# Re-slotted job tables for the per-pair pipeline on the Tensor, Scalar, Vector and GpSimd engines, with the expert selection split into two halves

A Trainium2 kernel in raw Bass, reviewed for correctness before it was run.

## The reference

~~~python
import numpy as np
import jax
import jax.numpy as jnp
def _softmax(x, axis=-1):
    return jax.nn.softmax(x, axis=axis)
def _gelu(x):
    return jax.nn.gelu(x, approximate=True)
def _silu(x):
    return jax.nn.silu(x)
def _sigmoid(x):
    return jax.nn.sigmoid(x)
def _layernorm(x, axis=-1, eps=1e-05):
    m = jnp.mean(x, axis=axis, keepdims=True)
    v = jnp.var(x, axis=axis, keepdims=True)
    return (x - m) / jnp.sqrt(v + eps)
def _scatter_add(tgt, idx, src, axis=0):
    return tgt.at[idx].add(src)
def _segment_sum(src, seg, n):
    return jax.ops.segment_sum(src, seg, n)
kernel_name = 'mk_prb_d1_jaxref_r4_5be171'
def setup_inputs(seed: int=0):
    np.random.seed(seed)
    _w = jnp.asarray
    def _L0_attn_setup():
        import jax, jax.numpy as jnp
        import numpy as np
        D_MODEL = 256
        NUM_HEADS = 16
        D_K = D_MODEL // NUM_HEADS
        BATCH, SEQ = (2, 512)
        key = jax.random.key(seed)
        k = jax.random.split(key, 5)
        std = np.sqrt(2.0 / (D_MODEL + D_MODEL)).astype(np.float32)
        return {'x': jax.random.normal(k[0], (BATCH, SEQ, D_MODEL), dtype=jnp.float32), 'WQ': jax.random.normal(k[1], (D_MODEL, D_MODEL), dtype=jnp.float32) * std, 'WK': jax.random.normal(k[2], (D_MODEL, D_MODEL), dtype=jnp.float32) * std, 'WV': jax.random.normal(k[3], (D_MODEL, D_MODEL), dtype=jnp.float32) * std, 'WO': jax.random.normal(k[4], (D_MODEL, D_MODEL), dtype=jnp.float32) * std}
    _L0_attn_in = _L0_attn_setup()
    def _L0_ffn_setup():
        import jax, jax.numpy as jnp
        import numpy as np
        D, H, P, E, K, F = (256, 16, 64, 8, 2, 1024)
        B, S = (2, 512)
        NROT = 32
        BASE = 10000.0
        EPS = 1e-05
        def _ln(x, g, b):
            m = jnp.mean(x, -1, keepdims=True)
            v = jnp.mean(jnp.square(x - m), -1, keepdims=True)
            return (x - m) * jax.lax.rsqrt(v + EPS) * g + b
        def _rope(x):
            xr, xp = (x[..., :NROT], x[..., NROT:])
            half = NROT // 2
            inv = BASE ** (-jnp.arange(half, dtype=jnp.float32) / half)
            ang = jnp.arange(x.shape[2], dtype=jnp.float32)[:, None] * inv[None, :]
            cos, sin = (jnp.cos(ang), jnp.sin(ang))
            x1, x2 = (xr[..., :half], xr[..., half:])
            xr = jnp.concatenate([x1 * cos - x2 * sin, x1 * sin + x2 * cos], -1)
            return jnp.concatenate([xr, xp], -1)
        def _gate(x, Wsel):
            s = jax.nn.sigmoid(jnp.einsum('bsd,hed->bhse', x, Wsel))
            _, idx = jax.lax.top_k(s, K)
            mask = jax.nn.one_hot(idx, E, dtype=s.dtype).sum(-2)
            return s * mask
        def _moe_attn(x, Wq, Wk, Wv, Wo, Wsel_v, Wsel_o):
            q = _rope(jnp.einsum('bsd,hdp->bhsp', x, Wq))
            k = _rope(jnp.einsum('bsd,hdp->bhsp', x, Wk))
            gv = _gate(x, Wsel_v)
            v = jnp.einsum('bsd,bhse,hedp->bhsp', x, gv, Wv)
            att = jax.nn.softmax(jnp.einsum('bhsp,bhtp->bhst', q, k) / np.sqrt(P), axis=-1)
            o = jnp.einsum('bhst,bhtp->bhsp', att, v)
            go = _gate(x, Wsel_o)
            return jnp.einsum('bhsp,bhse,hepd->bsd', o, go, Wo)
        key = jax.random.key(seed)
        ks = jax.random.split(key, 10)
        f = lambda k, sh: jax.random.normal(k, sh, jnp.float32) * 0.02
        return dict(src=jax.random.normal(ks[0], (B, S, D), jnp.float32), Wq=f(ks[1], (H, D, P)), Wk=f(ks[2], (H, D, P)), Wv=f(ks[3], (H, E, D, P)), Wo=f(ks[4], (H, E, P, D)), Wsel_v=f(ks[5], (H, E, D)), Wsel_o=f(ks[6], (H, E, D)), ln1_g=jnp.ones(D, jnp.float32), ln1_b=jnp.zeros(D, jnp.float32), ln2_g=jnp.ones(D, jnp.float32), ln2_b=jnp.zeros(D, jnp.float32), W1=f(ks[7], (D, F)), b1=jnp.zeros(F, jnp.float32), W2=f(ks[8], (F, D)), b2=jnp.zeros(D, jnp.float32))
    _L0_ffn_in = _L0_ffn_setup()
    _d = {'L0_attn_x': _L0_attn_in['x'], 'L0_attn_WQ': _L0_attn_in['WQ'], 'L0_attn_WK': _L0_attn_in['WK'], 'L0_attn_WV': _L0_attn_in['WV'], 'L0_attn_WO': _L0_attn_in['WO'], 'L0_ffn_Wq': _L0_ffn_in['Wq'], 'L0_ffn_Wk': _L0_ffn_in['Wk'], 'L0_ffn_Wv': _L0_ffn_in['Wv'], 'L0_ffn_Wo': _L0_ffn_in['Wo'], 'L0_ffn_Wsel_v': _L0_ffn_in['Wsel_v'], 'L0_ffn_Wsel_o': _L0_ffn_in['Wsel_o'], 'L0_ffn_ln1_g': _L0_ffn_in['ln1_g'], 'L0_ffn_ln1_b': _L0_ffn_in['ln1_b'], 'L0_ffn_ln2_g': _L0_ffn_in['ln2_g'], 'L0_ffn_ln2_b': _L0_ffn_in['ln2_b'], 'L0_ffn_W1': _L0_ffn_in['W1'], 'L0_ffn_b1': _L0_ffn_in['b1'], 'L0_ffn_W2': _L0_ffn_in['W2'], 'L0_ffn_b2': _L0_ffn_in['b2']}
    _x0 = _d['L0_attn_x']
    _d['L0_attn_x'] = jax.random.normal(jax.random.fold_in(jax.random.key(seed), 1), (8, 512, 256), dtype=_x0.dtype)
    del _x0
    return _d
def reference(L0_attn_x, L0_attn_WQ, L0_attn_WK, L0_attn_WV, L0_attn_WO, L0_ffn_Wq, L0_ffn_Wk, L0_ffn_Wv, L0_ffn_Wo, L0_ffn_Wsel_v, L0_ffn_Wsel_o, L0_ffn_ln1_g, L0_ffn_ln1_b, L0_ffn_ln2_g, L0_ffn_ln2_b, L0_ffn_W1, L0_ffn_b1, L0_ffn_W2, L0_ffn_b2):
    def _L0_attn_ref(x, WQ, WK, WV, WO):
        import jax, jax.numpy as jnp
        import numpy as np
        D_MODEL = 256
        NUM_HEADS = 16
        D_K = D_MODEL // NUM_HEADS
        BATCH, SEQ = (2, 512)
        B, S, E = x.shape
        mask = jnp.where(jnp.triu(jnp.ones((S, S), dtype=bool), k=1), -jnp.inf, 0.0).astype(x.dtype)
        def heads(W):
            return (x @ W).reshape(B, S, NUM_HEADS, D_K).transpose(0, 2, 1, 3)
        Q, K, V = (heads(WQ), heads(WK), heads(WV))
        score = jnp.einsum('bhqd,bhkd->bhqk', Q, K) / jnp.sqrt(jnp.asarray(D_K, x.dtype))
        score = score + mask
        score = score - jnp.max(score, axis=-1, keepdims=True)
        score = jnp.exp(score)
        score = score / jnp.sum(score, axis=-1, keepdims=True)
        out = jnp.einsum('bhqk,bhkd->bhqd', score, V)
        out = out.transpose(0, 2, 1, 3).reshape(B, S, E)
        return out @ WO
    def _L0_ffn_ref(src, Wq, Wk, Wv, Wo, Wsel_v, Wsel_o, ln1_g, ln1_b, ln2_g, ln2_b, W1, b1, W2, b2):
        import jax, jax.numpy as jnp
        import numpy as np
        D, H, P, E, K, F = (256, 16, 64, 8, 2, 1024)
        B, S = (2, 512)
        NROT = 32
        BASE = 10000.0
        EPS = 1e-05
        def _ln(x, g, b):
            m = jnp.mean(x, -1, keepdims=True)
            v = jnp.mean(jnp.square(x - m), -1, keepdims=True)
            return (x - m) * jax.lax.rsqrt(v + EPS) * g + b
        def _rope(x):
            xr, xp = (x[..., :NROT], x[..., NROT:])
            half = NROT // 2
            inv = BASE ** (-jnp.arange(half, dtype=jnp.float32) / half)
            ang = jnp.arange(x.shape[2], dtype=jnp.float32)[:, None] * inv[None, :]
            cos, sin = (jnp.cos(ang), jnp.sin(ang))
            x1, x2 = (xr[..., :half], xr[..., half:])
            xr = jnp.concatenate([x1 * cos - x2 * sin, x1 * sin + x2 * cos], -1)
            return jnp.concatenate([xr, xp], -1)
        def _gate(x, Wsel):
            s = jax.nn.sigmoid(jnp.einsum('bsd,hed->bhse', x, Wsel))
            _, idx = jax.lax.top_k(s, K)
            mask = jax.nn.one_hot(idx, E, dtype=s.dtype).sum(-2)
            return s * mask
        def _moe_attn(x, Wq, Wk, Wv, Wo, Wsel_v, Wsel_o):
            q = _rope(jnp.einsum('bsd,hdp->bhsp', x, Wq))
            k = _rope(jnp.einsum('bsd,hdp->bhsp', x, Wk))
            gv = _gate(x, Wsel_v)
            v = jnp.einsum('bsd,bhse,hedp->bhsp', x, gv, Wv)
            att = jax.nn.softmax(jnp.einsum('bhsp,bhtp->bhst', q, k) / np.sqrt(P), axis=-1)
            o = jnp.einsum('bhst,bhtp->bhsp', att, v)
            go = _gate(x, Wsel_o)
            return jnp.einsum('bhsp,bhse,hepd->bsd', o, go, Wo)
        src2 = _moe_attn(src, Wq, Wk, Wv, Wo, Wsel_v, Wsel_o)
        src = src + src2
        src = _ln(src, ln1_g, ln1_b)
        src2 = jax.nn.relu(src @ W1 + b1) @ W2 + b2
        src = src + src2
        return _ln(src, ln2_g, ln2_b)
    x = L0_attn_x
    xn = _layernorm(x, axis=-1)
    x = x + _L0_attn_ref(xn, L0_attn_WQ, L0_attn_WK, L0_attn_WV, L0_attn_WO) + _L0_ffn_ref(xn, L0_ffn_Wq, L0_ffn_Wk, L0_ffn_Wv, L0_ffn_Wo, L0_ffn_Wsel_v, L0_ffn_Wsel_o, L0_ffn_ln1_g, L0_ffn_ln1_b, L0_ffn_ln2_g, L0_ffn_ln2_b, L0_ffn_W1, L0_ffn_b1, L0_ffn_W2, L0_ffn_b2)
    return x
_drawn_inputs = setup_inputs
def setup_inputs(seed=0):
    import zlib
    import numpy as np
    out = dict(_drawn_inputs(seed))
    spreads = {'L0_ffn_ln1_g': (1.0, 0.2),
     'L0_ffn_ln1_b': (0.0, 0.1),
     'L0_ffn_ln2_g': (1.0, 0.2),
     'L0_ffn_ln2_b': (0.0, 0.1),
     'L0_ffn_b1': (0.0, 0.4),
     'L0_ffn_b2': (0.0, 0.1)}
    factors = {'L0_ffn_Wq': 8.0,
     'L0_ffn_Wk': 8.0,
     'L0_ffn_Wv': 8.0,
     'L0_ffn_Wo': 8.0,
     'L0_ffn_Wsel_v': 8.0,
     'L0_ffn_Wsel_o': 8.0}
    for name, (base, spread) in spreads.items():
        noise = np.random.default_rng([zlib.crc32(name.encode()), seed]).standard_normal(out[name].shape)
        drawn = base * np.exp(spread * noise) if base else spread * noise
        out[name] = jnp.asarray(drawn.astype(out[name].dtype))
    for name, factor in factors.items():
        out[name] = (out[name] * factor).astype(out[name].dtype)
    return out
~~~

## The kernel before

This version failed with a data race:

~~~text
RaceCondition: Single-core race (core 0)
READ(pt_e) without proper synchronization with prior op WRITE(pt_e) which is Activation instruction #118, but this READ is only synchronized with Activation instructions through #117.
Prior Instruction I-4335 : ACT Activation wait:S[t_full1]>=R[Activation_tmp_4332] out=[dt.float32@pt_e_set+2048:[[4096, 128], [512, 4], [1, 128]]] in=[dt.float32@bank5_set:[[512, 128], [1, 512]], 0, 1, 0] func=ActivationFunctionType.Copy  update:S[t_free1]++1
Current Instruction I-2580 :  PE Matmult out=[dt.float32@bank6_set+32768:[[512, 64], [1, 512]]] in=[dt.float32@pt_e_set+2048:[[4096, 128], [1, 512]], dt.float32@v_sb_set+64:[[512, 128], [1, 64]]] start_tensor_calc=True stop_tensor_calc=False tile_size=(128, 64) tile_position=(0, 64) 
~~~

Parts that the change does not touch are left out, as marked.

~~~python
from contextlib import ExitStack
import concourse.bass as bass
from concourse import mybir
B, S, D = 8, 512, 256
H = 16
CA = D // H
P, E = 64, 8
F = 1024
NROT = 32
HALF = NROT // 2
EPS = 1e-5
NP = 128
TT = S // NP
KC = D // NP
FC = F // NP
HP = H // 2
NQK = 4 * P
NA = 6 * CA
NG = 4 * E
NPROJ = NQK + NA + NG
STK = 6 * CA
STRIP = 2 * CA
BIG = 1e30
SIG_ONE = 17.4
PAIRS = B * HP
SLOTS = 8
UNITS = 2 * SLOTS
PRO, FIRST, INNER, LAST, TAIL = range(5)
BEHIND = ("R", "AT", "AC", "ON", "U", "UH", "UL", "J", "YA")
AHEAD = ("P", "V", "QK", "ST", "QH", "QL", "SO", "RP", "RS", "PA", "PB", "VN", "SQ", "SK", "EX", "CH")
PE_FILL = [[("P", 0), ("P", 1), ("P", 2), ("P", 3)],
           [("R", 0), ("AT", 0), ("AC", 0)],
           [("V", 0), ("V", 1), ("J", 0)],
           [("V", 2), ("J", 1), ("V", 3)],
           [("V", 4), ("J", 2), ("V", 5)],
           [("J", 3), ("V", 6), ("V", 7), ("QK", 0), ("QK", 1)],
           [("J", 4), ("J", 5)],
           [("ST", 0), ("ST", 1), ("J", 6), ("J", 7)]]
ACT_FILL = [[("P", 0), ("P", 1), ("P", 2), ("P", 3), ("EX", 0)],
            [("AT", 0), ("AC", 0), ("UH", 0), ("UH", 1)],
            [("UH", 2)],
            [("UH", 3)],
            [("UH", 4)],
            [("UH", 5), ("QH", 0), ("QH", 1)],
            [("UH", 6), ("UH", 7)],
            [("SO", 0), ("SO", 1)]]
DVE_FILL = [[],
            [("CH", 0), ("ON", 0), ("U", 0), ("U", 1)],
            [("V", 0), ("V", 1), ("U", 2)],
            [("V", 2), ("U", 3), ("V", 3)],
            [("V", 4), ("U", 4), ("V", 5)],
            [("U", 5), ("V", 6), ("V", 7), ("QL", 0), ("QL", 1)],
            [("U", 6), ("RECIP", 0), ("U", 7)],
            [("YA", 0)]]
POOL_FILL = [[],
             [("RP", 0), ("VC", 0), ("VA", 0), ("UL", 0)],
             [("UL", 1), ("RS", 0), ("PA", 0)],
             [("UL", 2), ("PB", 0)],
             [("UL", 3), ("SQ", 0)],
             [("UL", 4), ("VN", 0), ("SK", 0)],
             [("UL", 5), ("UL", 6)],
             [("RD", 0), ("UL", 7)]]
V_ORDER = [(0, 0), (0, 1), (1, 0), (1, 1), (0, 2), (0, 3), (1, 2), (1, 3)]
def present(kind, job):
    if job[0] in BEHIND:
        return kind in (INNER, LAST, TAIL)
    if job[0] in AHEAD:
        return kind in (PRO, FIRST, INNER)
    return kind in (FIRST, INNER, LAST)
def fill(kind, table, s):
    return [j for j in table[s] if present(kind, j)]
def fills(kind, table):
    jobs = [j for s in range(SLOTS) for j in fill(kind, table, s)]
    return sorted(jobs, key=lambda j: j[0] in ("QK", "ST")) if kind == PRO else jobs
W_JOBS = {k: [j for j in fills(k, PE_FILL) if j[0] in ("AT", "AC", "P", "V", "QK")] for k in range(5)}
NW = len(W_JOBS[INNER])
W_BASE = {PRO: 0, FIRST: len(W_JOBS[PRO]), INNER: len(W_JOBS[PRO]) + len(W_JOBS[FIRST]) - NW}
W_BASE[LAST] = W_BASE[INNER]
W_BASE[TAIL] = W_BASE[LAST] + len(W_JOBS[LAST])
def w_at(kind, it, job):
    i = W_BASE[kind] + W_JOBS[kind].index(job)
    return i % 2, it * (NW // 2) + i // 2, it * NW + i
def t_jobs(kind, bank):
    out = []
    for s in range(SLOTS):
        for j in fill(kind, PE_FILL, s):
            if (j[0] == "R" and bank == 0) or j == ("ST", bank):
                out.append(j)
        if kind in (FIRST, INNER, LAST):
            out.append(("turn", s))
    return out
T_JOBS = {(k, i): t_jobs(k, i) for k in range(5) for i in range(2)}
NT = [len(T_JOBS[INNER, i]) for i in range(2)]
T_BASE = {}
for i in range(2):
    T_BASE[PRO, i] = 0
    T_BASE[FIRST, i] = len(T_JOBS[PRO, i])
    T_BASE[INNER, i] = T_BASE[LAST, i] = T_BASE[FIRST, i] + len(T_JOBS[FIRST, i]) - NT[i]
    T_BASE[TAIL, i] = T_BASE[LAST, i] + len(T_JOBS[LAST, i])
def t_at(kind, it, bank, job):
    return it * NT[bank] + T_BASE[kind, bank] + T_JOBS[kind, bank].index(job)
def build(nc, x, wqk, wv, wo, w_out, w1, w2, b1, rows, ident, ident_h, mask, rope, rank, out):
    f32, bf16, f32r = mybir.dt.float32, mybir.dt.bfloat16, mybir.dt.float32r
    ALU, ACT, AX = mybir.AluOpType, mybir.ActivationFunctionType, mybir.AxisListType
    x_v = x.rearrange("b (t p) d -> b p t d", p=NP)
    out_v = out.rearrange("b (t p) d -> b p t d", p=NP)
    xs_d = nc.dram_tensor("xs_d", (B, 2, NP, S * KC), f32).ap()
    go_d = nc.dram_tensor("go_d", (PAIRS, 2, E, S), f32).ap()
    a_d = nc.dram_tensor("a_d", (B, 2, HP, 2, STRIP, S), f32).ap()
    rden_d = nc.dram_tensor("rden_d", (B, H, S), f32).ap()
    with ExitStack() as ctx:
        def sb(name, shape, dt=f32):
            return ctx.enter_context(nc.sbuf_tensor(name, shape, dt))
        def sem(name):
            return ctx.enter_context(nc.semaphore(name))
# ... lines 116 to 136 left out
        go = sb("go", [NP, E, S])
        raw = sb("raw", [NP, TT, NPROJ])
        rot = sb("rot", [NP, 4, TT, 4, HALF])
        part = sb("part", [NP, 4, TT, 3, CA], bf16)
# ... lines 141 to 172 left out
        def rows_view(ap):
            return ap.rearrange("q a (c n) -> q (a c) n", n=D)
        x_sb = [rows_view(pc8[:, 2 * i:2 * i + 2]) for i in range(2)]
        xn = [rows_view(pc8[:, 4 + 2 * i:6 + 2 * i]) for i in range(2)]
        x_high = [(q_h[:], k_h[:]), (u_h[:, 0], u_h[:, 1])]
        x_low = [(q_l[:], k_l[:]), (u_l[:, 0], u_l[:, 1])]
        level, one, two, odds = (vm[:, i // 2, i % 2 * (S // 2):i % 2 * (S // 2) + TT * NG].rearrange("q (t n) -> q t n", t=TT) for i in range(4))
        w1_sb = go[:, 0:4].rearrange("q (k a) s -> q k (a s)", k=KC)
        w2_sb = go[:, 4:8].rearrange("q a (c n) -> q (a c) n", n=D)
# ... lines 182 to 188 left out
        rden_b = oo
        rows_sb = raw[:].rearrange("q t n -> q (t n)")[:, 0:5 * D].rearrange("q (r n) -> q r n", n=D)
        w_out_sb = vm[:, 0].rearrange("q (k n) -> q k n", k=KC)
        fin = st[:, 0].rearrange("q (t n) -> q t n", t=TT)
        den_all, rden_all = st[:, 1].rearrange("q (g s) -> q g s", g=2), st[:, 0, 0:S]
        bank = [ctx.enter_context(nc.psum_tensor(f"bank{i}", [NP, S], f32)) for i in range(8)]
# ... lines 195 to 217 left out
        x_in = [sem("x_in0"), sem("x_in1")]
        odds_ready = sem("odds_ready")
        choose_step = sem("choose_step")
        go_ready = sem("go_ready")
        go_stored = sem("go_stored")
        go_in = [sem("go_in0"), sem("go_in1")]
        w_full = sem("w_full")
        w_free = [sem("w_free0"), sem("w_free1")]
        t_full = [sem("t_full0"), sem("t_full1")]
        t_free = [sem("t_free0"), sem("t_free1")]
# ... lines 228 to 261 left out
        def s1T_at(b):
            return max(0, 2 * b - 1)
        def wo_at(b):
            return 2 * b + 2 if b < B - 1 else 2 * b + 1
        block = ctx.enter_context(nc.Block())
        @block.sync
        def _(sp):
            for dst, src in ((ident_sb[:], ident), (ident_hb[:], ident_h), (mask_sb[:], mask), (rope_sb[:], rope),
                             (rank_sb[:], rank), (b1_sb[:], b1)):
                sp.dma_start(dst, src).then_inc(consts_in, 16)
            def load_wq(p):
                sp.dma_start(wq_st[:], wqk[bass.ds(p, 1)].rearrange("o q c -> (o q) c")).then_inc(wq_in, 16)
# ... lines 274 to 297 left out
            for i in range(2):
                sp.wait_ge(xs_out[i], 64 * B // 2)
            def load_x(b, half):
                sp.dma_start(xx.bitcast(f32)[:, half].rearrange("q l k c -> q (l k c)"), xs_d[bass.ds(b, 1), half].rearrange("o q c -> (o q) c")).then_inc(x_in[half], 16)
            def store_go(n):
                sp.wait_ge(go_ready, n + 1)
                for a in range(4):
                    sp.dma_start(go_d[bass.ds(n, 1)].rearrange("o j e (u v a c) -> (o v) (j e) u a c", u=2, v=2, a=4)[:, :, :, a, :],
                                 go_turned[a * 32:(a + 1) * 32, :].rearrange("q (u c) -> q u c", u=2)).then_inc(go_stored, 16)
            def load_go(n, half):
                es = slice(half * E // 2, (half + 1) * E // 2)
                sp.wait_ge(go_stored, n * 64 + 64)
                for j in range(2):
                    sp.dma_start(go[j * P:(j + 1) * P, es, :], go_d[bass.ds(n, 1), j, es, :].to_broadcast([P, E // 2, S])).then_inc(go_in[half], 16)
            def store_a(p, b, kind, it):
                at, prior, _ = w_at(kind, it, ("AC", 0))
                sp.wait_ge(w_free[at], prior + 1)
                for g in range(2):
                    sp.dma_start(a_d[bass.ds(b, 1), g, bass.ds(p, 1)].rearrange("o r j c s -> (o r j c) s"), a_out[2 * g * STRIP:2 * (g + 1) * STRIP, :]).then_inc(a_stored, 16)
            def v_full(kind, it, i):
                sp.wait_ge(w_full, w_at(kind, it, ("V", i))[2] + 1)
            def body(p, b, kind, before=None, after=None, weights=False, more=False):
                it = p * B + b
                if weights:
# ... lines 322 to 405 left out
        def _(pool):
# ... lines 407 to 410 left out
            pool.wait_ge(zeroed, 3)
            def halves(high, low, src, zeros, step, done):
                nc.gpsimd.tensor_tensor(high, src, zeros, ALU.add).then_inc(wsplit_step, 1)
                pool.wait_ge(wsplit_step, step)
                nc.gpsimd.tensor_tensor(low, src, high.bitcast(f32), ALU.subtract).then_inc(done, 1)
            def split_wq(p):
# ... lines 417 to 436 left out
            for b in range(B):
                split_x(b)
                if b in early:
                    early[b]()
            def body(kind, it, p=None, wv_next=False, wo_now=False):
                n = it + 1 if kind != PRO else 0
                def step(k):
                    pool.wait_ge(pool_step, n * 5 + k)
                def proj_done():
                    for t in (TT - 2, TT - 1):
                        at, prior, _ = w_at(kind, it, ("P", t))
                        pool.wait_ge(w_free[at], prior + 1)
                src = raw[:, :, NQK:NQK + 4 * CA].rearrange("q t (g c) -> q g t c", g=4)
                zeros = zero_hb[:, 0:4 * TT * CA].rearrange("q (g t c) -> q g t c", g=4, t=TT)
# ... lines 451 to 456 left out
                def do(job):
                    name, e = job
                    if name == "VC":
                        if kind != FIRST:
                            pool.wait_ge(w_full, w_at(kind, it, ("AT", 0))[2] + 1)
                        pool.wait_ge(v_ready, it * 8 + 8)
                        nc.gpsimd.tensor_tensor(v_sb[:].rearrange("q t j c -> q (t j c)"), v_next[:].rearrange("q t j c -> q (t j c)"), zero_hb[:], ALU.add).then_inc(vc_ready, 1)
                    elif name == "VA":
                        if kind != FIRST:
                            pool.wait_ge(w_full, w_at(kind, it, ("AC", 0))[2] + 1)
                        pool.wait_ge(stack_ready, it + 1)
                        nc.gpsimd.tensor_tensor(va[:, :, :, 0:CA], va_next[:], zero_hb[:, 0:TT * 2 * CA].rearrange("q (t j c) -> q t j c", t=TT, j=2), ALU.add).then_inc(vc_ready, 1)
                    elif name == "UL":
                        of = it - 1 if kind != TAIL else it
                        pool.wait_ge(uh_done, of * E + e + 1)
                        nc.gpsimd.tensor_tensor(u_l[:, e % 2], uf[:, e % 2], u_h.bitcast(f32)[:, e % 2], ALU.subtract).then_inc(ul_done, 1)
                    elif name == "RD":
# ... lines 474 to 476 left out
                        nc.gpsimd.tensor_tensor(rden_w[:].rearrange("q t j c -> q (t j) c"), rden[:].rearrange("q t j -> q (t j)").unsqueeze(2).to_broadcast([NP, TT * 2, P]),
                                                zero_hb[:].rearrange("q (t c) -> q t c", c=P), ALU.add).then_inc(rden_wide, 1)
                    elif name == "RP":
                        proj_done()
# ... lines 481 to 484 left out
                        nc.gpsimd.tensor_tensor(rot[:, 2], a, sin, ALU.mult)
                        nc.gpsimd.tensor_tensor(rot[:, 3], c, cos, ALU.mult).then_inc(pool_step, 1)
                    elif name == "RS":
                        step(1)
                        nc.gpsimd.tensor_tensor(a, rot[:, 0], rot[:, 1], ALU.subtract)
                        nc.gpsimd.tensor_tensor(c, rot[:, 2], rot[:, 3], ALU.add).then_inc(rope_ready, 1)
                    elif name == "PA":
                        nc.gpsimd.tensor_tensor(part[:, :, :, 0, :], src, zeros, ALU.add).then_inc(pool_step, 1)
                        step(2)
                        nc.gpsimd.tensor_tensor(rest, src, part[:, :, :, 0, :], ALU.subtract).then_inc(pool_step, 1)
                    elif name == "PB":
                        step(3)
                        nc.gpsimd.tensor_tensor(part[:, :, :, 1, :], rest, zeros, ALU.add).then_inc(pool_step, 1)
                        step(4)
                        nc.gpsimd.tensor_tensor(part[:, :, :, 2, :], rest, part[:, :, :, 1, :], ALU.subtract).then_inc(pool_step, 1)
# ... lines 500 to 522 left out
                if wv_next:
                    for j in range(2):
                        pool.wait_ge(w_full, w_at(kind, it, ("V", 5 + 2 * j))[2] + 1)
                        split_wv(p + 1, j)
            body(PRO, 0)
# ... lines 528 to 544 left out
            for b in range(B):
                pool.wait_ge(acc_ready, b + 1)
                nc.gpsimd.tensor_tensor(acc, acc, rows_sb[:, 2:3, :].to_broadcast([NP, TT, D]), ALU.mult).then_inc(fin_step, 1)
                pool.wait_ge(fin_step, 2 * b + 1)
                nc.gpsimd.tensor_tensor(acc, acc, rows_sb[:, 3:4, :].to_broadcast([NP, TT, D]), ALU.add).then_inc(fin_step, 1)
                pool.wait_ge(fin_step, 2 * b + 2)
                pool.wait_ge(resid_ready, b + 1)
                if b > 0:
                    pool.wait_ge(out_stored, 16 * b)
                else:
                    pool.wait_ge(rden_out, 16)
                nc.gpsimd.tensor_tensor(fin, acc, x_c[b % 2], ALU.add).then_inc(fin_ready, 1)
        @block.tensor
        def _(pe):
# ... lines 559 to 596 left out
            def body(kind, it):
                n = it + 1 if kind != PRO else 0
                of = it if kind == TAIL else it - 1
                def w_bank(job):
                    at, prior, _ = w_at(kind, it, job)
                    if kind != PRO or W_JOBS[PRO].index(job) > 1:
                        pe.wait_ge(w_free[at], prior)
                    return wbank[at]
                def t_bank(i, job):
# ... lines 606 to 705 left out
                def heads_ready():
                    for i in range(2):
                        at, prior, _ = w_at(kind, it, ("QK", i))
                        pe.wait_ge(w_free[at], prior + 1)
                    pe.wait_ge(qk_high, 2 * n + 2)
                def stack_turned():
                    for i in range(2):
                        if kind == FIRST:
                            pe.wait_ge(t_free[i], t_at(PRO, 0, i, ("ST", i)) + 1)
                        elif kind == INNER or kind == LAST:
                            pe.wait_ge(t_free[i], t_at(INNER, it, i, ("ST", i)) + 1 - NT[i])
                if kind in (PRO, TAIL):
                    for job in fills(kind, PE_FILL):
# ... lines 719 to 723 left out
                for s in range(SLOTS):
# ... lines 725 to 728 left out
                    elif kind != LAST:
                        heads_ready()
                        scores(0, n)
                    for job in fill(kind, PE_FILL, s):
                        do(job)
                    turn(s)
# ... lines 735 to 742 left out
            for i in range(2):
                at, prior, _ = w_at(TAIL, PAIRS - 1, (("AT", "AC")[i], 0))
                pe.wait_ge(w_free[at], prior + 1)
            for i in range(2):
                pe.wait_ge(t_free[i], t_at(LAST, PAIRS - 1, i, ("turn", 7)) + 1)
            pe.wait_ge(t_free[0], t_at(TAIL, PAIRS - 1, 0, ("R", 0)) + 1)
            def c_bank(name, at):
                if at > 0:
                    pe.wait_ge(c_free[name], at)
                return cbank[name]
            def turn_y(b):
                for i in range(2):
# ... lines 755 to 766 left out
            def hidden(b, f):
# ... lines 768 to 773 left out
                mm.then_inc(c_full[f"f{f % 2}"], 1)
            def rows_of(name, at, lhs, w, chunks):
                for i in range(2):
                    o = c_bank(f"{name}{i}", at)
                    for t in (2 * i, 2 * i + 1):
                        for k in range(chunks):
# ... lines 780 to 797 left out
        def _(act):
# ... lines 799 to 823 left out
            def body(kind, it):
                n = it + 1 if kind != PRO else 0
                of = it if kind == TAIL else it - 1
                def turned(s):
                    qt = s // 2
                    m = TT if s % 2 == 0 else qt + 1
                    dst = pt_e if s % 2 == 0 else pt_c
                    for j in range(2):
                        act.wait_ge(t_full[j], t_at(kind, it, j, ("turn", s)) + 1)
                        nc.scalar.activation(dst[:, j, 0:m, qt * NP:(qt + 1) * NP], tbank[j][:, 0:m * NP].rearrange("q (c m) -> q c m", m=NP),
                                             ACT.Copy).then_inc(t_free[j], 1)
                def w_filled(job):
                    at, prior, total = w_at(kind, it, job)
                    act.wait_ge(w_full, total + 1)
                    return wbank[at], w_free[at]
                def do(job):
                    name, i = job
                    if name == "P":
                        o, free = w_filled(job)
                        if i == 0 and kind != PRO:
                            act.wait_ge(stack_ready, n)
                            act.wait_ge(go_ready, n)
                        nc.scalar.activation(raw[:, i, :], o[:, 0:NPROJ], ACT.Copy).then_inc(free, 1)
                    elif name == "EX":
                        for t in range(TT):
                            at, prior, _ = w_at(kind, it, ("P", t))
                            act.wait_ge(w_free[at], prior + 1)
                        if kind != PRO:
                            act.wait_ge(go_ready, n)
                        nc.scalar.activation(odds, raw[:, :, NQK + NA:], ACT.Exp, scale=-1.0).then_inc(odds_ready, 1)
                    elif name == "QH":
                        o, _ = w_filled(("QK", i))
                        nc.scalar.activation((q_h, k_h)[i][:], o[:], ACT.Copy, scale=(P ** -0.5, 1.0)[i]).then_inc(qk_high, 1)
                    elif name == "SO":
                        act.wait_ge(t_full[i], t_at(kind, it, i, ("ST", i)) + 1)
                        nc.scalar.activation(stackT[:, 2 * i:2 * i + 2, :], tbank[i].bitcast(bf16)[0:STK, :].rearrange("q (g s) -> q g s", g=2),
                                             ACT.Copy, scale=(CA ** -0.5, 1.0)[i]).then_inc(t_free[i], 1)
                    elif name == "AT":
                        o, free = w_filled(job)
                        nc.scalar.activation(oo[:, 0], o[:], ACT.Copy).then_inc(free, 1)
                    elif name == "AC":
                        o, free = w_filled(job)
                        act.wait_ge(a_stored, 32 * of + 16)
                        nc.scalar.activation(a_out[:], o[:], ACT.Copy).then_inc(free, 1)
                    else:
                        act.wait_ge(u_ready, of * E + i + 1)
                        act.wait_ge(o_done, of * E + i - 1) if kind == TAIL or i > 1 else None
                        nc.scalar.activation(u_h[:, i % 2], uf[:, i % 2], ACT.Copy).then_inc(uh_done, 1)
                if kind in (PRO, TAIL):
                    for job in fills(kind, ACT_FILL):
                        do(job)
                    if kind == PRO:
                        exps(0, 0)
                    return
                for s in range(SLOTS):
                    if s < SLOTS - 1:
                        exps(s + 1, it)
                    elif kind != LAST:
                        exps(0, n)
                    for job in fill(kind, ACT_FILL, s):
                        do(job)
                    turned(s)
# ... lines 886 to 909 left out
        def _(dve):
# ... lines 911 to 914 left out
            def made(ins):
# ... lines 916 to 918 left out
                dve.wait_ge(norm_step, nb)
            def normalize(dst, src, n):
                for t in range(TT):
                    last = nc.vector.bn_stats(stats[:, t, :], src(t))
                made(last)
                for t in range(TT):
                    last = nc.vector.bn_aggr(mv[:, t, :], stats[:, t, :])
                made(last)
                nc.vector.tensor_scalar(var[:], mv[:, :, 1], EPS, None, ALU.add).then_inc(var_ready, 1)
                dve.wait_ge(root_ready, n + 1)
                made(nc.vector.reciprocal(rstd[:], root[:]))
                made(nc.vector.tensor_tensor(root[:], var[:], rstd[:], ALU.mult))
                made(nc.vector.tensor_tensor(root[:], root[:], rstd[:], ALU.mult))
                made(nc.vector.tensor_scalar(root[:], root[:], -0.5, 1.5, ALU.mult, ALU.add))
                made(nc.vector.tensor_tensor(rstd[:], rstd[:], root[:], ALU.mult))
                for t in range(TT):
                    last = nc.vector.tensor_scalar(dst[:, t, :], src(t), mv[:, t, 0:1], rstd[:, t:t + 1], ALU.subtract, ALU.mult)
                return last
            def norm_in(b):
                dve.wait_ge(xa_in[b % 2], 16 * (b // 2) + 16)
                if b > 1:
                    dve.wait_ge(a_full[b % 2 * KC + 1], b // 2)
                normalize(xn[b % 2], lambda t: x_sb[b % 2][:, t, :], b).then_inc(xn_ready, 1)
            for b in range(B):
                norm_in(b)
            CHOOSE = 17
            n_c = 0
            def row_max(s, n):
                w = S if s % 2 == 0 else (s // 2 + 1) * NP
                for j in range(2):
                    dve.wait_ge(s_full, n * UNITS + 2 * s + j + 1)
                    nc.vector.tensor_reduce(nmax[:, 2 * s + j:2 * s + j + 1], sbank[j][:, 0:w], AX.X, ALU.max, negate=True).then_inc(nmax_ready, 1)
            def body(kind, it):
                n = it + 1 if kind != PRO else 0
                of = it if kind == TAIL else it - 1
                def w_filled(job):
                    at, prior, total = w_at(kind, it, job)
                    dve.wait_ge(w_full, total + 1)
                    return wbank[at], w_free[at], prior + 1
                def v_gate(i):
                    j, t = V_ORDER[i]
                    o, free, count = w_filled(("V", i))
                    if i == 0:
                        if kind != PRO:
                            dve.wait_ge(vc_ready, 2 * n)
                    g = gv[:, t, j:j + 1, :].to_broadcast([NP, P, E])
                    m = vm[:, i % 2].rearrange("q (c e) -> q c e", e=E)
                    nc.vector.tensor_tensor(m, o[:].rearrange("q (c e) -> q c e", e=E), g, ALU.mult).then_inc(free, 1)
                    dve.wait_ge(free, count)
                    nc.vector.tensor_reduce(v_next[:, t, j, :], m, AX.X, ALU.add).then_inc(v_ready, 1)
                def choose():
                    nonlocal n_c
                    n_c = 0
                    def step(ins):
                        nonlocal n_c
                        n_c += 1
                        ins.then_inc(choose_step, 1)
                        dve.wait_ge(choose_step, n * CHOOSE + n_c)
                    def groups(ap):
                        return ap.rearrange("q t (g e) -> q t g e", e=E)
                    for t in (TT - 2, TT - 1):
                        at, prior, _ = w_at(kind, it, ("P", t))
                        dve.wait_ge(w_free[at], prior + 1)
                    top = best[:].rearrange("q (t g) -> q t g", t=TT)
                    top_b = top.unsqueeze(3).to_broadcast([NP, TT, 4, E])
                    rank_b = rank_sb[:, None, None, :].to_broadcast([NP, TT, 4, E])
                    step(nc.vector.tensor_scalar(level, raw[:, :, NQK + NA:], SIG_ONE, None, ALU.min))
                    for dst in (one, two):
                        step(nc.vector.tensor_reduce(top, groups(level), AX.X, ALU.max))
                        step(nc.vector.tensor_tensor(groups(dst), groups(level), top_b, ALU.is_equal))
                        step(nc.vector.tensor_tensor(groups(dst), groups(dst), rank_b, ALU.mult))
                        step(nc.vector.tensor_reduce(top, groups(dst), AX.X, ALU.max))
                        step(nc.vector.tensor_tensor(groups(dst), groups(dst), top_b, ALU.is_equal))
                        if dst is one:
                            step(nc.vector.scalar_tensor_tensor(level, one, -BIG, level, ALU.mult, ALU.add))
                    step(nc.vector.tensor_tensor(one, one, two, ALU.add))
                    dve.wait_ge(odds_ready, n + 1)
                    step(nc.vector.tensor_scalar(odds, odds, 1.0, None, ALU.add))
                    step(nc.vector.reciprocal(odds, odds))
                    step(nc.vector.tensor_tensor(gv[:].rearrange("q t j e -> q t (j e)"), odds[:, :, 0:2 * E], one[:, :, 0:2 * E], ALU.mult))
                    step(nc.vector.tensor_tensor(go_rows[:].rearrange("q (t n) -> q t n", t=TT), odds[:, :, 2 * E:], one[:, :, 2 * E:], ALU.mult))
                    if kind != PRO:
                        dve.wait_ge(go_stored, 64 * n)
                    nc.vector.transpose(go_turned[:], go_rows[:]).then_inc(go_ready, 1)
                    assert n_c == CHOOSE, n_c
                def do(job):
                    name, i = job
                    if name == "V":
                        v_gate(i)
                    elif name == "CH":
                        choose()
                    elif name == "QL":
                        o, free, _ = w_filled(("QK", i))
                        dve.wait_ge(qk_high, 2 * n + i + 1)
                        if i == 0:
                            last = nc.vector.scalar_tensor_tensor(q_l[:], o[:], P ** -0.5, q_h.bitcast(f32)[:], ALU.mult, ALU.subtract)
                        else:
                            last = nc.vector.tensor_tensor(k_l[:], o[:], k_h.bitcast(f32)[:], ALU.subtract)
                        last.then_inc(free, 1)
                    elif name == "RECIP":
                        dve.wait_ge(exp_done, it * UNITS + 14)
                        if kind != FIRST:
                            dve.wait_ge(rden_wide, it)
                        nc.vector.reciprocal(rden[:].rearrange("q t j -> q (t j)"), den[:].rearrange("q t j -> q (t j)")).then_inc(rden_ready, 1)
                    elif name == "ON":
                        _, free, count = w_filled(("AT", 0))
                        dve.wait_ge(free, count)
                        r = t_at(kind, it, 0, ("R", 0)) + 1
                        dve.wait_ge(t_full[0], r)
                        nc.vector.tensor_tensor(oo[:, 1], oo[:, 0], tbank[0][:], ALU.mult).then_inc(t_free[0], 1)
                        dve.wait_ge(t_free[0], r)
                    elif name == "U":
                        if i % 4 == 0:
                            dve.wait_ge(go_in[i // 4], 32 * of + 32)
                        if i > 1 or kind == TAIL:
                            dve.wait_ge(ul_done, of * E + i - 1)
                        nc.vector.tensor_tensor(uf[:, i % 2], oo[:, 1], go[:, i], ALU.mult).then_inc(u_ready, 1)
                    else:
                        dve.wait_ge(o_done, of * E + E)
                        b = (it + 7) & 7 if kind == INNER else of % B
                        for k in range(KC):
                            y = y_sb[:, bass.ds(b, 1), k, :].rearrange("q o s -> q (o s)")
                            last = nc.vector.tensor_tensor(y, ybank[k][:], y, ALU.add)
                        last.then_inc(y_free, 1)
                if kind in (PRO, TAIL):
                    for job in fills(kind, DVE_FILL):
                        do(job)
                    if kind == PRO:
                        row_max(0, 0)
                    return
                for s in range(SLOTS):
                    if s < SLOTS - 1:
                        row_max(s + 1, it)
                    elif kind != LAST:
                        row_max(0, n)
                    for job in fill(kind, DVE_FILL, s):
                        do(job)
            body(PRO, 0)
# ... lines 1057 to 1061 left out
            def row(i):
                return rows_sb[:, i:i + 1, :].to_broadcast([NP, TT, D])
            def first_norm(b, n):
                for i in range(2):
# ... lines 1066 to 1070 left out
                for i in range(2):
                    nc.vector.memset(primer[:, 3 + i:4 + i], 0.0).then_inc(c_free[f"y{i}"], 1)
                made(nc.vector.tensor_tensor(s1[b % 2], s1[b % 2], row(0), ALU.mult))
                nc.vector.tensor_tensor(s1[b % 2], s1[b % 2], row(1), ALU.add).then_inc(s1_ready, 1)
            def with_bias(b):
                dve.wait_ge(s1_ready, b + 1)
                for k in range(KC):
                    dve.wait_ge(c_full[f"w{k}"], s1T_at(b) + 1)
                made(nc.vector.tensor_tensor(s1[b % 2], s1[b % 2], row(4), ALU.add))
            dve.wait_ge(c_in, 32)
            dve.wait_ge(den_in, 32)
            made(nc.vector.tensor_tensor(den_all[:, 0, NP:S], den_all[:, 0, NP:S], den_all[:, 1, NP:S], ALU.add))
            nc.vector.reciprocal(rden_all, den_all[:, 0]).then_inc(rden_made, 1)
            first_norm(0, B)
            for b in range(B):
# ... lines 1086 to 1088 left out
                dve.wait_ge(aT_in, 96 * b + 96)
                made(nc.vector.tensor_tensor(aT[:, :, NP:S], aT[:, :, NP:S], aT_late[:, :, NP:S], ALU.add))
                nc.vector.tensor_tensor(aT[:], aT[:], rden_b[:], ALU.mult).then_inc(aT_ready, 1)
                if b > 0:
                    dve.wait_ge(fin_ready, b)
                for i in range(2):
                    dve.wait_ge(c_full[f"z{i}"], b + 1)
                    made(nc.vector.tensor_tensor(acc[:, 2 * i:2 * i + 2, :], cbank[f"z{i}"][:].rearrange("q (t d) -> q t d", t=2), s1[b % 2][:, 2 * i:2 * i + 2, :], ALU.add))
                    nc.vector.memset(primer[:, 5:6], 0.0).then_inc(c_free[f"z{i}"], 1)
                normalize(acc, lambda t: acc[:, t, :], B + 2 * b + (2 if b + 1 < B else 1)).then_inc(acc_ready, 1)
                dve.wait_ge(xc_in[b % 2], 16 * (b // 2) + 16)
                for i in range(2):
                    dve.wait_ge(c_full[f"w{i}"], wo_at(b) + 1)
                    last = nc.vector.tensor_tensor(x_c[b % 2][:, 2 * i:2 * i + 2, :], cbank[f"w{i}"][:].rearrange("q (t d) -> q t d", t=2), x_c[b % 2][:, 2 * i:2 * i + 2, :], ALU.add)
                    last.then_inc(c_free[f"w{i}"], 1)
                dve.wait_ge(c_free["w1"], wo_at(b) + 1)
                nc.vector.memset(primer[:, 6:7], 0.0).then_inc(resid_ready, 1)
def kernel(**inputs):
# ... lines 1107 to 1112 left out
    def chunks(w):
        return np.ascontiguousarray(w.reshape(-1, NP, w.shape[1]).transpose(1, 0, 2))
    f = "L0_ffn_"
    cols = []
# ... lines 1117 to 1126 left out
    inv = np.float32(10000.0) ** (-np.arange(HALF, dtype=np.float32) / np.float32(HALF))
    ang = np.arange(S, dtype=np.float32)[:, None] * inv[None, :]
    rope = np.stack([np.cos(ang), np.sin(ang)]).astype(np.float32).reshape(2, TT, NP, HALF).transpose(2, 0, 1, 3)
    bf = ml_dtypes.bfloat16
    mask = np.where(np.arange(NP)[None, :] > np.arange(NP)[:, None], -BIG, 0.0).astype(bf)
    rank = np.broadcast_to(np.arange(E, 0, -1, dtype=np.float32), (NP, E))
    arrays = {
# ... lines 1134 to 1140 left out
    args = [nc.dram_tensor("in_" + k, v.shape, mb.dt.from_np(v.dtype), kind="ExternalInput").ap() for k, v in arrays.items()]
    out = nc.dram_tensor("out", (B, S, D), mb.dt.float32, kind="ExternalOutput").ap()
    build(nc, *args, out)
    r = run_bass_kernel_spmd(nc, [{"in_" + k: v for k, v in arrays.items()}], core_ids=[0])
    return r.results[0]["out"]
~~~

## The change

The change reorders the work that fills the eight slots of each head pair. The previous pair's `AT` and `R` now run in slot 0 and `AC` in slot 1, so they read `pt_e` and `pt_c` before `turn(0)` and `turn(1)` refill those buffers. Projections, value gating and output products are spread more evenly over the slots. `choose` is cut into `CH 0` and `CH 1` so that the Vector engine never holds one long block of selection work.

~~~diff
--- before.py
+++ after.py
@@ -27,40 +27,40 @@
 UNITS = 2 * SLOTS
 PRO, FIRST, INNER, LAST, TAIL = range(5)
 BEHIND = ("R", "AT", "AC", "ON", "U", "UH", "UL", "J", "YA")
 AHEAD = ("P", "V", "QK", "ST", "QH", "QL", "SO", "RP", "RS", "PA", "PB", "VN", "SQ", "SK", "EX", "CH")
-PE_FILL = [[("P", 0), ("P", 1), ("P", 2), ("P", 3)],
-           [("R", 0), ("AT", 0), ("AC", 0)],
-           [("V", 0), ("V", 1), ("J", 0)],
-           [("V", 2), ("J", 1), ("V", 3)],
-           [("V", 4), ("J", 2), ("V", 5)],
-           [("J", 3), ("V", 6), ("V", 7), ("QK", 0), ("QK", 1)],
-           [("J", 4), ("J", 5)],
-           [("ST", 0), ("ST", 1), ("J", 6), ("J", 7)]]
-ACT_FILL = [[("P", 0), ("P", 1), ("P", 2), ("P", 3), ("EX", 0)],
-            [("AT", 0), ("AC", 0), ("UH", 0), ("UH", 1)],
+PE_FILL = [[("AT", 0), ("R", 0), ("P", 0)],
+           [("AC", 0), ("P", 1), ("P", 2), ("J", 0), ("P", 3)],
+           [("J", 1), ("J", 2)],
+           [("V", 0), ("J", 3), ("V", 1)],
+           [("V", 2), ("J", 4), ("V", 3)],
+           [("QK", 0), ("QK", 1), ("J", 5), ("V", 4)],
+           [("V", 5), ("J", 6), ("V", 6)],
+           [("V", 7), ("ST", 0), ("ST", 1), ("J", 7)]]
+ACT_FILL = [[("AT", 0), ("P", 0)],
+            [("AC", 0), ("UH", 0), ("P", 1), ("P", 2), ("UH", 1), ("P", 3), ("EX", 0)],
             [("UH", 2)],
             [("UH", 3)],
             [("UH", 4)],
-            [("UH", 5), ("QH", 0), ("QH", 1)],
-            [("UH", 6), ("UH", 7)],
-            [("SO", 0), ("SO", 1)]]
-DVE_FILL = [[],
-            [("CH", 0), ("ON", 0), ("U", 0), ("U", 1)],
-            [("V", 0), ("V", 1), ("U", 2)],
-            [("V", 2), ("U", 3), ("V", 3)],
-            [("V", 4), ("U", 4), ("V", 5)],
-            [("U", 5), ("V", 6), ("V", 7), ("QL", 0), ("QL", 1)],
-            [("U", 6), ("RECIP", 0), ("U", 7)],
-            [("YA", 0)]]
-POOL_FILL = [[],
-             [("RP", 0), ("VC", 0), ("VA", 0), ("UL", 0)],
-             [("UL", 1), ("RS", 0), ("PA", 0)],
-             [("UL", 2), ("PB", 0)],
-             [("UL", 3), ("SQ", 0)],
-             [("UL", 4), ("VN", 0), ("SK", 0)],
-             [("UL", 5), ("UL", 6)],
-             [("RD", 0), ("UL", 7)]]
+            [("QH", 0), ("QH", 1), ("UH", 5)],
+            [("UH", 6)],
+            [("SO", 0), ("SO", 1), ("UH", 7)]]
+DVE_FILL = [[("ON", 0), ("U", 0)],
+            [("U", 1)],
+            [("U", 2), ("CH", 0)],
+            [("CH", 1), ("V", 0), ("U", 3), ("V", 1)],
+            [("V", 2), ("U", 4), ("V", 3)],
+            [("QL", 0), ("QL", 1), ("V", 4), ("U", 5)],
+            [("V", 5), ("U", 6), ("RECIP", 0), ("V", 6)],
+            [("V", 7), ("U", 7), ("YA", 0)]]
+POOL_FILL = [[("VC", 0)],
+             [("UL", 0), ("VA", 0), ("UL", 1)],
+             [("UL", 2), ("RP", 0)],
+             [("UL", 3), ("RS", 0), ("PA", 0)],
+             [("UL", 4), ("PB", 0), ("VN", 0)],
+             [("SQ", 0), ("UL", 5)],
+             [("SK", 0), ("UL", 6), ("RD", 0)],
+             [("UL", 7)]]
 V_ORDER = [(0, 0), (0, 1), (1, 0), (1, 1), (0, 2), (0, 3), (1, 2), (1, 3)]
 def present(kind, job):
     if job[0] in BEHIND:
         return kind in (INNER, LAST, TAIL)
@@ -965,36 +965,40 @@
                     m = vm[:, i % 2].rearrange("q (c e) -> q c e", e=E)
                     nc.vector.tensor_tensor(m, o[:].rearrange("q (c e) -> q c e", e=E), g, ALU.mult).then_inc(free, 1)
                     dve.wait_ge(free, count)
                     nc.vector.tensor_reduce(v_next[:, t, j, :], m, AX.X, ALU.add).then_inc(v_ready, 1)
-                def choose():
+                def choose(half):
                     nonlocal n_c
-                    n_c = 0
+                    n_c = half * CHOOSE // 2
                     def step(ins):
                         nonlocal n_c
                         n_c += 1
                         ins.then_inc(choose_step, 1)
                         dve.wait_ge(choose_step, n * CHOOSE + n_c)
                     def groups(ap):
                         return ap.rearrange("q t (g e) -> q t g e", e=E)
-                    for t in (TT - 2, TT - 1):
-                        at, prior, _ = w_at(kind, it, ("P", t))
-                        dve.wait_ge(w_free[at], prior + 1)
                     top = best[:].rearrange("q (t g) -> q t g", t=TT)
                     top_b = top.unsqueeze(3).to_broadcast([NP, TT, 4, E])
                     rank_b = rank_sb[:, None, None, :].to_broadcast([NP, TT, 4, E])
-                    step(nc.vector.tensor_scalar(level, raw[:, :, NQK + NA:], SIG_ONE, None, ALU.min))
-                    for dst in (one, two):
+                    def first_best(dst):
                         step(nc.vector.tensor_reduce(top, groups(level), AX.X, ALU.max))
                         step(nc.vector.tensor_tensor(groups(dst), groups(level), top_b, ALU.is_equal))
                         step(nc.vector.tensor_tensor(groups(dst), groups(dst), rank_b, ALU.mult))
                         step(nc.vector.tensor_reduce(top, groups(dst), AX.X, ALU.max))
                         step(nc.vector.tensor_tensor(groups(dst), groups(dst), top_b, ALU.is_equal))
-                        if dst is one:
-                            step(nc.vector.scalar_tensor_tensor(level, one, -BIG, level, ALU.mult, ALU.add))
+                    if half == 0:
+                        for t in (TT - 2, TT - 1):
+                            at, prior, _ = w_at(kind, it, ("P", t))
+                            dve.wait_ge(w_free[at], prior + 1)
+                        step(nc.vector.tensor_scalar(level, raw[:, :, NQK + NA:], SIG_ONE, None, ALU.min))
+                        first_best(one)
+                        step(nc.vector.scalar_tensor_tensor(level, one, -BIG, level, ALU.mult, ALU.add))
+                        dve.wait_ge(odds_ready, n + 1)
+                        step(nc.vector.tensor_scalar(odds, odds, 1.0, None, ALU.add))
+                        assert n_c == CHOOSE // 2, n_c
+                        return
+                    first_best(two)
                     step(nc.vector.tensor_tensor(one, one, two, ALU.add))
-                    dve.wait_ge(odds_ready, n + 1)
-                    step(nc.vector.tensor_scalar(odds, odds, 1.0, None, ALU.add))
                     step(nc.vector.reciprocal(odds, odds))
                     step(nc.vector.tensor_tensor(gv[:].rearrange("q t j e -> q t (j e)"), odds[:, :, 0:2 * E], one[:, :, 0:2 * E], ALU.mult))
                     step(nc.vector.tensor_tensor(go_rows[:].rearrange("q (t n) -> q t n", t=TT), odds[:, :, 2 * E:], one[:, :, 2 * E:], ALU.mult))
                     if kind != PRO:
@@ -1005,9 +1009,9 @@
                     name, i = job
                     if name == "V":
                         v_gate(i)
                     elif name == "CH":
-                        choose()
+                        choose(i)
                     elif name == "QL":
                         o, free, _ = w_filled(("QK", i))
                         dve.wait_ge(qk_high, 2 * n + i + 1)
                         if i == 0:
~~~

## The check

The check is the build for the chip, then a run in the instruction-level simulator with its race detector on. The run must end, and the outputs must be finite and agree with the reference within bounds. The ways it can end:

A. it passes
B. a data race: two accesses to the same memory (SBUF, PSUM or DRAM) that nothing orders, a PSUM bank conflict among them
C. a semaphore race: a wait that different increments can meet, or an increment or clear that is not ordered with a wait and can change what the wait sees
D. deadlock or hang: instructions wait on each other for ever, whether the build finds the cycle, the simulator stops, or the run times out
E. NaN or inf turns up in an output or on the way
F. wrong values: finite, but they differ from the reference by more than the check allows
G. a read of memory that was never written or still holds another tile's data, or an access out of bounds
H. the build refuses the kernel: no space, an operand or instruction that the hardware rules do not allow, or a check of the builder such as low-precision accumulation
I. the chip stops the program with an error

## The review, before the run

**The old race on `pt_e`.** Previously `AT` sat in slot 1, after `turn(0)` of the new pair, so ACT could overwrite `pt_e[:, j, :, 0:128]` first. Now PE runs `AT` before `turn(0)` and `AC` before `turn(1)`. `turned(s)` waits on `t_full[j]`, which PE raises after those matmuls. PE matmuls complete in program order (Trainium skill, "TensorE: Matmul & The Clock Gate"). This is closed.

**`choose` counts.** Half 0 makes 1 + 5 + 1 + 1 = 8 steps, and `CHOOSE // 2` is 8. Half 1 starts at `1 * 17 // 2` = 8 and makes 5 + 1 + 1 + 1 + 1 = 9, ending at 17. Both asserts hold. `level`, `one` and `odds` live in `vm`, but only `U` jobs can stand between the halves, and `V 0` follows `CH 1`.

**`odds` against the previous `V 7`.** `EX` writes into `vm[:, 1]`, which the `V 7` reduce reads. ACT passes `UH 0` first, which waits for a later DVE instruction (`U 0`). In FIRST, the `exps` ordering after `row_max` should cover it, though `exps` itself is not shown. Looks safe.

**`v_sb`, `va`, `raw`, `q_h`.** `VC` and `VA` wait on `w_full` of `AT` and `AC`. `P 0` waits on `stack_ready` and `go_ready`. `QH` waits on `w_full` of `QK`, which PE issues after the last even-slot scores. Safe.

**W ring in steady state.** INNER has 16 jobs, which is even, and the bases come to 0, 14 and 12, so numbering is continuous. PE order ends `V0 V1 V2 V3 QK0 QK1 V4 V5 V6 V7`. DVE drains `V0 V1 V2 V3 QL0 QL1 V4 V5 V6 V7`. These agree, and the U/UH/UL/J chain has no cycle in FIRST, INNER or LAST.

**W ring in PRO: least trust.** PRO does not use table order for PE. `fills` applies `sorted(jobs, key=lambda j: j[0] in ("QK", "ST")) if kind == PRO`, and `W_JOBS[PRO]` is built from it. The PE order is therefore P0–P3 (indices 0–3), V0–V7 (4–11), QK0 (12), QK1 (13).

DVE goes through the same `fills`, but its job is called `QL`, not `QK`, so the sort leaves it in place. With BEHIND jobs and `RECIP` removed, the new DVE order in PRO is `CH0, CH1, V0, V1, V2, V3, QL0, QL1, V4, V5, V6, V7`. The old table put `QL` after `V 7`, so the two orders used to agree.

With numbers:
- DVE finishes V0–V3 and reaches `QL 0`. Its `w_filled(("QK", 0))` waits `w_full >= 13`.
- PE issues V4 (index 8, bank 0) once V2 is freed, and V5 (index 9, bank 1) once V3 is freed. `w_full` is then 10.
- V6 is index 10 on bank 0 with `prior` = 5. `w_bank` waits `w_free[0] >= 5`; the PRO exemption covers only indices 0 and 1.
- P0, P2, V0 and V2 have given 4. The fifth increment belongs to V4's `tensor_tensor` on DVE, which stands behind `QL 0` and `QL 1` in the same in-order stream.

PE waits for DVE to free V4, and DVE waits for PE to fill QK0. No other engine frees V4 or raises `w_full`. ACT blocks as well, at `QH 0` on the same count. The hidden PE `V` branch must use `w_bank`, because there are only two W banks. This happens before the first pair begins, so steady-state faults cannot show earlier. Loading, splitting and normalising are unchanged and were passed by the preceding version, which ran as far as an `AT`.

**Other points.** On Pool, PRO now runs `VN` before `SQ`; the visible `pool_step` increments still total five per body. TAIL order is consistent across the engines. Numerics and shapes are untouched.

Chances: A 3%, B 3%, C 1%, D 90%, E 0.5%, F 1%, G 0.5%, H 1%, I 0%.

Forecast: D

## The result

The version deadlocked.

~~~text
DeadlockException: Deadlock detected!
simulate(): machine quiescent with 41 timeline(s) still parked — deadlock:
  core 0 I-1011: parked on SemWait { wait: SyncWait { sync_type: semaphore, id: 152, ant_name: Some("v_ready"), wait_mode: sem_ge_imm, wait_value: Some(8), wait_reg: None }, receive_overhead_ns: 35 }
  core 0 I-1013: parked on DeviceAcquire { device: Engine { engine: Pool, component: WAIT_STAGE }, role: OTHER, parts: DeviceParts { mask: 65535, mode: 0 } }
  core 0 I-1015: parked on DeviceAcquire { device: Engine { engine: Pool, component: WAIT_STAGE }, role: OTHER, parts: DeviceParts { mask: 65535, mode: 0 } }
  core 0 I-131: parked on SemWait { wait: SyncWait { sync_type: semaphore, id: 138, ant_name: Some("w_full"), wait_mode: sem_ge_imm, wait_value: Some(12), wait_reg: None }, receive_overhead_ns: 0 }
  core 0 I-2163: parked on DeviceAcquire { device: Engine { engine: PE, component: WAIT_STAGE }, role: OTHER, parts: DeviceParts { mask: 65535, mode: 0 } }
  core 0 I-2163: parked on SemWait { wait: SyncWait { sync_type: semaphore, id: 139, ant_name: Some("w_free0"), wait_mode: sem_ge_imm, wait_value: Some(5), wait_reg: None }, receive_overhead_ns: 29 }
  core 0 I-2164: parked on DeviceAcquire { device: Engine { engine: PE, component: WAIT_STAGE }, role: OTHER, parts: DeviceParts { mask: 65535, mode: 0 } }
  core 0 I-2165: parked on DeviceAcquire { device: Engine { engine: PE, component: WAIT_STAGE }, role: OTHER, parts: DeviceParts { mask: 65535, mode: 0 } }
  core 0 I-2166: parked on DeviceAcquire { device: Engine { engine: PE, component: WAIT_STAGE }, role: OTHER, parts: DeviceParts { mask: 65535, mode: 0 } }
  core 0 I-2167: parked on DeviceAcquire { device: Engine { engine: PE, component: WAIT_STAGE }, role: OTHER, parts: DeviceParts { mask: 65535, mode: 0 } }
  core 0 I-2168: parked on DeviceAcquire { device: Engine { engine: PE, component: WAIT_STAGE }, role: OTHER, parts: DeviceParts { mask: 65535, mode: 0 } }
  core 0 I-2170: parked on DeviceAcquire { device: Engine { engine: PE, component: WAIT_STAGE }, role: OTHER, parts: DeviceParts { mask: 65535, mode: 0 } }
  core 0 I-2171: parked on DeviceAcquire { device: Engine { engine: PE, component: WAIT_STAGE }, role: OTHER, parts: DeviceParts { mask: 65535, mode: 0 } }
  core 0 I-2177: parked on DeviceAcquire { device: Engine { engine: PE, component: WAIT_STAGE }, role
~~~

## The repair

A later version passed the same check. Against the failing version:

~~~diff
--- before.py
+++ after.py
@@ -43,19 +43,19 @@
             [("UH", 4)],
             [("QH", 0), ("QH", 1), ("UH", 5)],
             [("UH", 6)],
             [("SO", 0), ("SO", 1), ("UH", 7)]]
 DVE_FILL = [[("ON", 0), ("U", 0)],
             [("U", 1)],
             [("U", 2), ("CH", 0)],
             [("CH", 1), ("V", 0), ("U", 3), ("V", 1)],
             [("V", 2), ("U", 4), ("V", 3)],
-            [("QL", 0), ("QL", 1), ("V", 4), ("U", 5)],
+            [("QL", 0), ("QL", 1), ("U", 5), ("V", 4)],
             [("V", 5), ("U", 6), ("RECIP", 0), ("V", 6)],
             [("V", 7), ("U", 7), ("YA", 0)]]
 POOL_FILL = [[("VC", 0)],
              [("UL", 0), ("VA", 0), ("UL", 1)],
              [("UL", 2), ("RP", 0)],
              [("UL", 3), ("RS", 0), ("PA", 0)],
              [("UL", 4), ("PB", 0), ("VN", 0)],
              [("SQ", 0), ("UL", 5)],
              [("SK", 0), ("UL", 6), ("RD", 0)],
@@ -65,19 +65,19 @@
     if job[0] in BEHIND:
         return kind in (INNER, LAST, TAIL)
     if job[0] in AHEAD:
         return kind in (PRO, FIRST, INNER)
     return kind in (FIRST, INNER, LAST)
 def fill(kind, table, s):
     return [j for j in table[s] if present(kind, j)]
 def fills(kind, table):
     jobs = [j for s in range(SLOTS) for j in fill(kind, table, s)]
-    return sorted(jobs, key=lambda j: j[0] in ("QK", "ST")) if kind == PRO else jobs
+    return sorted(jobs, key=lambda j: j[0] in ("QK", "ST", "QH", "QL", "SO")) if kind == PRO else jobs
 W_JOBS = {k: [j for j in fills(k, PE_FILL) if j[0] in ("AT", "AC", "P", "V", "QK")] for k in range(5)}
 NW = len(W_JOBS[INNER])
 W_BASE = {PRO: 0, FIRST: len(W_JOBS[PRO]), INNER: len(W_JOBS[PRO]) + len(W_JOBS[FIRST]) - NW}
 W_BASE[LAST] = W_BASE[INNER]
 W_BASE[TAIL] = W_BASE[LAST] + len(W_JOBS[LAST])
 def w_at(kind, it, job):
     i = W_BASE[kind] + W_JOBS[kind].index(job)
     return i % 2, it * (NW // 2) + i // 2, it * NW + i
 def t_jobs(kind, bank):
@@ -843,19 +843,19 @@
                         if i == 0 and kind != PRO:
                             act.wait_ge(stack_ready, n)
                             act.wait_ge(go_ready, n)
                         nc.scalar.activation(raw[:, i, :], o[:, 0:NPROJ], ACT.Copy).then_inc(free, 1)
                     elif name == "EX":
                         for t in range(TT):
                             at, prior, _ = w_at(kind, it, ("P", t))
                             act.wait_ge(w_free[at], prior + 1)
                         if kind != PRO:
-                            act.wait_ge(go_ready, n)
+                            act.wait_ge(v_ready, 8 * n)
                         nc.scalar.activation(odds, raw[:, :, NQK + NA:], ACT.Exp, scale=-1.0).then_inc(odds_ready, 1)
                     elif name == "QH":
                         o, _ = w_filled(("QK", i))
                         nc.scalar.activation((q_h, k_h)[i][:], o[:], ACT.Copy, scale=(P ** -0.5, 1.0)[i]).then_inc(qk_high, 1)
                     elif name == "SO":
                         act.wait_ge(t_full[i], t_at(kind, it, i, ("ST", i)) + 1)
                         nc.scalar.activation(stackT[:, 2 * i:2 * i + 2, :], tbank[i].bitcast(bf16)[0:STK, :].rearrange("q (g s) -> q g s", g=2),
                                              ACT.Copy, scale=(CA ** -0.5, 1.0)[i]).then_inc(t_free[i], 1)
                     elif name == "AT":
~~~

## Which parts matter

Each of these was run through the same check:

- only the part of the repair at lines 52 to 52 (from `[("QL", 0), ("QL", 1), ("V", 4), ("U", 5)],`) of the failing version: deadlocked, as before
- only the part of the repair at lines 74 to 74 (from `return sorted(jobs, key=lambda j: j[0] in ("QK", "ST")) if kind == PRO`) of the failing version: deadlocked, as before
- only the part of the repair at lines 852 to 852 (from `act.wait_ge(go_ready, n)`) of the failing version: deadlocked, as before
- the repair without its part at lines 52 to 52 (from `[("QL", 0), ("QL", 1), ("V", 4), ("U", 5)],`) of the failing version: deadlocked, as before
- the repair without its part at lines 74 to 74 (from `return sorted(jobs, key=lambda j: j[0] in ("QK", "ST")) if kind == PRO`) of the failing version: deadlocked, as before
- the repair without its part at lines 852 to 852 (from `act.wait_ge(go_ready, n)`) of the failing version: passed the check

## Why

**Fault one: the prologue, the deadlock the tool printed.** `fills` reorders the PRO list with `sorted(jobs, key=lambda j: j[0] in ("QK", "ST"))`. This moves PE's `QK` behind every `V`. The DVE job that drains `QK` is named `QL`, so the sort leaves it where the table puts it. The new table puts it before `V 4`.

- PE, PRO: P0–P3 (indices 0–3), V0–V7 (4–11), QK0 (12), QK1 (13), ST.
- DVE, PRO: CH0, CH1, V0–V3, QL0, QL1, V4–V7.

DVE drains V0–V3 and then waits at `QL 0` for `w_full >= 13`. PE fills V4 (index 8) and V5 (index 9), which brings `w_full` to 10.

V6 is index 10 on bank 0, with `prior` 5, so PE waits for `w_free0 >= 5`. P0, P2, V0 and V2 gave four increments. The fifth comes from V4's multiply on DVE, which stands after `QL 0` in DVE's order. QK0 stands after V6 in PE's order, so neither engine can move.

The message shows I-2163 parked on `w_free0` with `wait_value: Some(5)`. The `w_full` wait for 12 and the `v_ready` wait for 8 need V7 filled and all eight gated values, so they are consequences. The printed text is cut off before any DVE wait appears. That DVE is at `QL 0` comes from the code.

**Fault two: inside an INNER pair, hidden behind the first.** In slot 5, PE has `("QK", 0), ("QK", 1), ("J", 5), ("V", 4)`. DVE has `("QL", 0), ("QL", 1), ("V", 4), ("U", 5)`. DVE's `V 4` waits for PE's `V 4`, which PE issues only after `J 5`. `J 5` consumes the halves of product 5. `UH 5` waits on `u_ready` from `U 5`, and `UL 5` waits on `uh_done`. `U 5` stands after `V 4` on DVE, which closes the loop. FIRST has no `U` or `J`, and LAST has no `V`, so only INNER can stop here. The wait inside `J` is in left-out lines. The message of this second deadlock was not printed.

**The repair.** The new sort key puts `QL` after `V 7` in PRO, so DVE drains in the order PE fills. Swapping slot 5 to `("U", 5), ("V", 4)` matches PE's `J 5` before `V 4`.

The runs show that both are needed. Either alone deadlocked, and the repair without either deadlocked. Both change the order itself, so they cure the fault and do not merely silence the check. Within the new key, `QH` and `SO` already stand last in ACT's PRO list, so by the tables only `QL` has an effect. A key without them was not run.

**The third part.** Replacing `act.wait_ge(go_ready, n)` with `act.wait_ge(v_ready, 8 * n)` has nothing to do with the deadlock. Alone it deadlocked, and the repair without it passed. It orders `EX`, which writes `odds` in `vm[:, 1]`, directly after the previous pair's reduces. The check passed without that wait, so nothing shown proves it necessary.

## On a chip

A chip should hang too, and the run would time out; this was not run on one. The semaphore waits are in the program itself. The Trainium skill ("Debugging Trainium Hangs") lists unsatisfiable semaphore waits as a cause of hangs, and "TensorE: Matmul & The Clock Gate" says VectorE's queue is strict FIFO and matmuls keep program order, so no reordering would break either cycle.

## The review in hindsight

The forecast was right, and the printed deadlock was found exactly. The deciding step was to expand PRO for both engines and notice that the sort keys on `QK` while the DVE job "is called `QL`, not `QK`". Its `w_free[0] >= 5` for V6 is the wait that the tool printed.

There is one harmless slip: by the tables no `U` job stands between `CH 0` and `CH 1`; within a pair `row_max(4, it)` does, and it does not touch `vm`. There is one flaw that matters. The steady-state paragraph compares the orders of `V`, `QK` and `QL` alone, finds that they agree, and adds that "the U/UH/UL/J chain has no cycle in FIRST, INNER or LAST". The paragraph shows no check of the two chains together.

They meet in slot 5. PE's row reads `("J", 5), ("V", 4)` and DVE's reads `("V", 4), ("U", 5)`. Since `UH 5` needs `U 5`, a `V 4` placed before `U 5` waits on a PE job that itself waits on `U 5`. The two rows, read side by side, show this. Slots 3, 4 and 6 put the matching jobs in the same relative order. A fix built from the review alone could have been the new sort key by itself, and the run without the slot 5 swap deadlocked.

## What to carry to other kernels

When per-engine job tables are reordered, expand the final list for every engine and every kind of pass, including any sort or filter applied afterwards. Check that a producer job and its consumer, which may have a different name, are moved together. Then merge all chains that share in-order engines: each chain can be consistent alone and still form a cycle with another. A deadlock in the prologue hides any later one, so a fix for the printed wait should be followed by the same trace of the steady state.
